# A change to a kernel

A Trainium2 kernel in raw Bass. Each change is traced through the code before it is run; then its result is given, and at the end why.

## The inputs

From the reference program:

~~~python
kernel_name = 'mk_gnn_ffn_d1_gnn_r32_b0f516'
~~~

The reference program's inputs, by name, type and shape:

~~~text
x: float32 [3125, 256]
src: int32 [53125]
dst: int32 [53125]
L0_gnn_Wq: float32 [256, 256]
L0_gnn_bq: float32 [256]
L0_gnn_Wk: float32 [256, 256]
L0_gnn_bk: float32 [256]
L0_gnn_Wv: float32 [256, 256]
L0_gnn_bv: float32 [256]
L0_gnn_Wskip: float32 [256, 256]
L0_gnn_bskip: float32 [256]
L0_gnn_ln1_g: float32 [256]
L0_gnn_ln1_b: float32 [256]
L0_gnn_W1: float32 [256, 1024]
L0_gnn_b1: float32 [1024]
L0_gnn_W2: float32 [1024, 256]
L0_gnn_b2: float32 [256]
L0_gnn_ln2_g: float32 [256]
L0_gnn_ln2_b: float32 [256]
L0_ffn_Wr: float32 [256, 8]
L0_ffn_br: float32 [8]
L0_ffn_W1: float32 [8, 256, 256]
L0_ffn_b1: float32 [8, 256]
L0_ffn_g1: float32 [8, 256]
L0_ffn_be1: float32 [8, 256]
L0_ffn_m1: float32 [8, 256]
L0_ffn_v1: float32 [8, 256]
L0_ffn_W2: float32 [8, 256, 256]
L0_ffn_b2: float32 [8, 256]
L0_ffn_g2: float32 [8, 256]
L0_ffn_be2: float32 [8, 256]
L0_ffn_m2: float32 [8, 256]
L0_ffn_v2: float32 [8, 256]
L0_ffn_Wo: float32 [8, 256, 256]
L0_ffn_bo: float32 [8, 256]
~~~

## The kernel

This version passes the check below. Parts that the changes do not touch are left out, as marked.

~~~python
from contextlib import ExitStack
import concourse.bass as bass
from concourse import mybir
F32 = mybir.dt.float32
BF16 = mybir.dt.bfloat16
F32R = mybir.dt.float32r
I32 = mybir.dt.int32
ALU = mybir.AluOpType
ACT = mybir.ActivationFunctionType
AX = mybir.AxisListType
P = 128
N, HID, E = 3125, 256, 53125
H, D = 4, 64
FF = 4 * HID
NB, BP = 25, 125
KC = HID // P
# ... lines 17 to 19 left out
TG, TP = 2, TILES // 2
# ... lines 21 to 23 left out
SG, SP_ = 2, STEPS // 2
# ... lines 25 to 28 left out
HW_ = D + 1
HALFW = H * HW_
# ... lines 31 to 36 left out
NQ, NA, NO = 4, 2, 4
GU = 5
G = NB // GU
GN = GU * BP
HALF = (GN + 1) // 2
HALVES = [(0, HALF), (HALF, GN)]
NE = 8
GNP = GN + 1
HALF_P = HALF + HALF % 2
HALVES_P = [(0, HALF_P), (HALF_P, GNP)]
# ... lines 47 to 50 left out
def held(eng, turn):
    eng.sem_inc(turn, 1)
def project(nc, ctx, io, keep):
    c = ExitStack()
    with c:
        def sb(name, shape, dt=F32):
            return c.enter_context(nc.sbuf_tensor(name, shape, dt))
        def pb(name, shape):
            return c.enter_context(nc.psum_tensor(name, shape, F32))
        def sem(name):
            return ctx.enter_context(nc.semaphore(name))
        xs = sb("xs", [BP, NB, HID])
# ... lines 63 to 86 left out
        before = sb("before", [TP, TG, NB])
# ... lines 88 to 91 left out
        first = sb("first", [NB, 1])
# ... lines 93 to 107 left out
        psT = [pb(f"psT{b}", [P, 512]) for b in range(2)]
# ... lines 109 to 117 left out
        s_xn, s_tr, s_xt, s_pr = sem("s_xn"), sem("s_tr"), sem("s_xt"), sem("s_pr")
# ... lines 119 to 132 left out
        NR = 4
# ... lines 134 to 259 left out
        def _(pe):
            pe.wait_ge(s_w, 64)
            def rows(t, n):
                pe.wait_ge(s_xn, t + 1)
                for k in range(KC):
                    last = nc.tensor.transpose(psT[n % 2][:, k * BP:(k + 1) * BP], xn[:, n, k * P:(k + 1) * P],
                                               ident[0:BP, 0:BP])
                last.then_inc(s_tr, 1)
            def products(t, b, fresh):
# ... lines 269 to 271 left out
                for w, ps in ((wqk, psW[b][0]), (wvs, psW[b][1])):
                    for k in range(KC):
                        last = nc.tensor.matmul(ps[0:BP, :], xnT[:, b, k, :], w[:, k, :], start=(k == 0), stop=(k == KC - 1))
                last.then_inc(s_pr, 1)
            def at(i, j):
# ... lines 277 to 279 left out
                if is_place(i, j, 3):
                    pe.wait_ge(s_tab, 7)
                    for g in range(TG):
                        last = nc.tensor.matmul(psX[0][0:NB, 0:1], before[:, g, :], ones[0:TP, 0:1],
# ... lines 284 to 302 left out
            for k, ps in ((0, psT[0]), (1, psT[1]), (2, psW[1][1])):
                for l in range(LT):
                    for g in range(SG):
                        at = l * STEPS + g * SP_
                        last = nc.tensor.matmul(ps[0:1, at:at + SP_], mins[:, k, l, g:g + 1], ident[0:SP_, 0:SP_],
# ... lines 308 to 310 left out
        def _(dve):
# ... lines 312 to 359 left out
            def rows(t, n, fresh):
                b = n % 2
                dve.wait_ge(s_pr, t + 1)
                if not fresh:
                    dve.wait_ge(s_r1, t - 1)
                    if b == 0:
                        dve.wait_ge(s_kvo[0], 8 * t)
                        dve.wait_ge(s_reso[0], 8 * t)
                    else:
                        dve.wait_ge(s_kvo[1], 8 * t - 8)
                        dve.wait_ge(s_reso[1], 8 * t - 8)
                nc.vector.tensor_tensor(rest[:, b, :], psW[b][1][0:BP, HID:2 * HID], xn[:, n, :], ALU.add).then_inc(s_rest, 1)
                nc.vector.tensor_tensor(q32[:, b, :], psW[b][0][0:BP, 0:HID], bqk[:, 0:HID], ALU.add).then_inc(s_q, 1)
                nc.vector.tensor_tensor(kvst[:, b, HALFW:HALFW + HID], psW[b][0][0:BP, HID:2 * HID], bqk[:, HID:2 * HID], ALU.add)
                nc.vector.tensor_tensor(kvst[:, b, 0:HALFW].rearrange("p (h e) -> p h e", h=H)[:, :, 0:D],
                                        psW[b][1][0:BP, 0:HID].rearrange("p (h d) -> p h d", h=H),
                                        bvs[:, 0:HID].rearrange("p (h d) -> p h d", h=H), ALU.add)
                dve.wait_ge(s_rest, t + 1)
                nc.vector.tensor_tensor(resst[:, b, :], rest[:, b, :], bvs[:, HID:2 * HID], ALU.add).then_inc(s_row, 1)
# ... lines 379 to 427 left out
def attend(nc, ctx, io, keep):
    c = ExitStack()
    with c:
        def sb(name, shape, dt=F32):
            return c.enter_context(nc.sbuf_tensor(name, shape, dt))
        def pb(name, shape):
            return c.enter_context(nc.psum_tensor(name, shape, F32))
        def sem(name):
            return ctx.enter_context(nc.semaphore(name))
# ... lines 437 to 472 left out
        s_turn = [sem("s_turn_sp"), sem("s_turn_pool"), sem("s_turn_pe")]
# ... lines 474 to 493 left out
        def live(i, j, fresh, lag=0):
# ... lines 495 to 519 left out
        def _(pool):
            def at(i, j, fresh):
# ... lines 522 to 525 left out
                if j % CP == 0:
# ... lines 527 to 531 left out
                    nc.gpsimd.tensor_copy(idx[:, par, :], keep["srcI"][:, bass.ds(W * cc, W)]).then_inc(s_idx, 1)
# ... lines 533 to 550 left out
        def _(act):
            def at(i, j, fresh):
                m = CR * i + j // CP - 1
                jj = j % CP
                if staged(i, j, fresh):
                    if jj == 0:
                        act.wait_ge(s_mp, NT * m + T_IN)
                        nc.scalar.activation(nrow[:, 0:P], psM[0:R, P:2 * P], ACT.Copy).then_inc(s_nrow, 1)
# ... lines 559 to 564 left out
                if live(i, j, fresh, PV_LAG):
# ... lines 566 to 568 left out
                    for k in range(LT if shared(i, j) is False else 1):
                        for h in range(H):
                            row = ring[:, LT * (sj % CP) + k, sj // CP, h * HW_:(h + 1) * HW_]
                            last = nc.scalar.activation(row[:, 0:D], row[:, 0:D], ACT.Copy, scale=row[:, D:HW_])
                    last.then_inc(s_pv, 1)
            walk(act, at)
        @block.tensor
        def _(pe):
            def expand(i, j, fresh):
# ... lines 578 to 583 left out
                for k in range(LT):
                    w = LT * jj + k
                    for part in range(3):
                        last = nc.tensor.matmul(psQ[j % NQ][:, k * HID:(k + 1) * HID], ohT[par][:, w * P:(w + 1) * P],
                                                q3[:, part, bass.ds(blk, 1), :].rearrange("p a d -> p (a d)"),
                                                start=(part == 0), stop=(part == 2))
                last.then_inc(s_qe, 1)
            def rest(i, j, fresh):
# ... lines 592 to 594 left out
                if live(i, j, fresh, SUM_LAG):
# ... lines 596 to 603 left out
                    for k in range(LT):
                        last = nc.tensor.matmul(psA[sj % NA][0:BP, 0:HALFW], oh[:, sj % NO, k, :],
                                                ring[:, LT * (sj % CP) + k, sj // CP, :], start=(k == 0), stop=(k == LT - 1))
                    last.then_inc(s_agg, 1)
# ... lines 608 to 647 left out
        def _(dve):
# ... lines 649 to 652 left out
            def build(turn, cc, q):
# ... lines 654 to 656 left out
                nc.vector.tensor_scalar(noh[:, q:q + 1], ohT[q % 2][:, 0:1], -1.0, 1.0, ALU.mult, ALU.add).then_inc(s_noh, 1)
            build(0, 0, 0)
            def maximum(i, j, part):
# ... lines 660 to 665 left out
                if at == (0, 0):
                    dve.wait_ge(s_alpha, CP * m + CP)
                    nc.vector.tensor_tensor(alm[:, :, :], alpha[:, mpar, :, :],
                                            valN[:, bass.ds(W * m, W)].unsqueeze(1).broadcast_to([P, H, W]), ALU.add).then_inc(s_mv, 1)
                if at == (1, 0):
                    dve.wait_ge(s_mp, mp + T_IN)
                    dve.wait_ge(s_nrow, m + 1)
                    nc.vector.tensor_tensor_scan(out=F1[:, :], data0=nrow[:, 0:P], data1=psM[0:R, 0:P], initial=NEG,
                                                 op0=ALU.add, op1=ALU.max).then_inc(s_mv, 1)
# ... lines 675 to 677 left out
                if at == (2, 1):
                    seen(V_TAIL)
                    nc.vector.tensor_tensor_scan(out=carry[:, :, :].rearrange("p h w -> p (h w)"),
                                                 data0=keep["fwd"][:, bass.ds(m, 1), :, :].rearrange("p c h w -> p (c h w)"),
                                                 data1=tails[:, :, :].rearrange("p h w -> p (h w)"),
                                                 initial=NEG, op0=ALU.add, op1=ALU.max).then_inc(s_mv, 1)
# ... lines 684 to 689 left out
                if at == (3, 1):
                    seen(V_CIN)
                    nc.vector.tensor_tensor_scan(out=F2[:, :], data0=nrow[:, 0:P], data1=psM[0:R, 0:P], initial=cin[:, 0:1],
                                                 op0=ALU.add, op1=ALU.max).then_inc(s_mv, 1)
                if at == (3, 2):
                    seen(V_F2)
                    nc.vector.tensor_tensor_scan(out=B1[:, ::-1], data0=nrow[:, 1:P + 1][:, ::-1], data1=F2[:, ::-1], initial=NEG,
                                                 op0=ALU.add, op1=ALU.max).then_inc(s_mv, 1)
# ... lines 698 to 700 left out
                if at == (4, 1):
                    seen(V_HEAD)
                    nc.vector.tensor_tensor_scan(out=back[:, :, :].rearrange("p h w -> p (h w)")[:, ::-1],
                                                 data0=keep["bwd"][:, bass.ds(m, 1), :, :].rearrange("p c h w -> p (c h w)"),
                                                 data1=heads[:, :, :].rearrange("p h w -> p (h w)")[:, ::-1],
                                                 initial=NEG, op0=ALU.add, op1=ALU.max).then_inc(s_mv, 1)
                if at == (4, 2):
                    seen(V_BACK)
                    nc.vector.tensor_tensor(iv[:, :, :], back[:, :, 1:W + 1],
                                            keep["nxt"][:, bass.ds(m, 1), :].broadcast_to([1, H, W]), ALU.add).then_inc(s_mv, 1)
                    nc.vector.tensor_tensor(fd[:, :], tails[:, :, 0], back[:, :, 0], ALU.subtract).then_inc(s_mv, 1)
                if at == (5, 0):
# ... lines 713 to 715 left out
                    nc.vector.tensor_scalar(oh0[:, :], iotaF[0:1, 0:BP], dstR[0:1, bass.ds(W * m, 1)], None,
# ... lines 717 to 719 left out
                if at == (5, 1):
                    seen(V_BIN)
                    nc.vector.tensor_tensor_scan(out=Gm[:, ::-1], data0=nrow[:, 1:P + 1][:, ::-1], data1=F2[:, ::-1],
                                                 initial=bin_[:, 0:1], op0=ALU.add, op1=ALU.max).then_inc(s_mv, 1)
                if at == (6, 0):
                    dve.wait_ge(s_mp, mp + T_OUT)
                    nc.vector.tensor_tensor(dif[:, :, :], alm[:, :, :], psM[:, 256:256 + R].rearrange("p (h w) -> p h w", h=H),
                                            ALU.subtract).then_inc(s_mv, 1)
                if at == (7, 0):
                    dve.wait_ge(s_mp, mp + T_FAC)
                    at_noh = (j // CP - 1) % CR
                    nc.vector.tensor_scalar(fac[:, :], psM[0:BP, 400:400 + H], noh[:, at_noh:at_noh + 1], None,
                                            ALU.add).then_inc(s_mv, 1)
            def at(i, j, fresh):
# ... lines 734 to 736 left out
                if live(i, j, fresh, ADD_LAG):
                    b = step - ADD_LAG
                    blk = nc.vector.value_load(brow[0:1, bass.ds(b, 1)], min_val=0, max_val=NB - 1)
# ... lines 740 to 756 left out
                if live(i, j, fresh, SUM_LAG - 1):
# ... lines 758 to 761 left out
                    nc.vector.tensor_tensor(oh[:, sj % NO, :, :], iotaF[:, 0:BP].unsqueeze(1).broadcast_to([P, LT, BP]),
                                            dstR[:, bass.ds(LT * bo, LT)].unsqueeze(2).broadcast_to([P, LT, BP]),
# ... lines 764 to 768 left out
                if live(i, j, fresh, ADD_LAG):
# ... lines 770 to 775 left out
                    row = acc[:, bass.ds(blk, 1), :].rearrange("p a d -> p (a d)")
                    nc.vector.tensor_tensor(row, row, psA[sj % NA][0:BP, 0:HALFW], ALU.add).then_inc(s_acc, 1)
                if now:
                    maximum(i, j, 2)
                if live(i, j, fresh):
                    dve.wait_ge(s_prod, step + 1)
                    nc.vector.tensor_reduce(alpha[:, q % 2, :, LT * jj:LT * jj + LT].rearrange("p h w -> p w h"),
                                            prod[:, j % 2, :].rearrange("p (k h d) -> p k h d", k=LT, h=H), AX.X, ALU.add
                                            ).then_inc(s_alpha, 1)
                if (j - ADD_LAG + 1) % CP == 0 and live(i, j, fresh, ADD_LAG - 1):
                    br = step - ADD_LAG + 1
                    m = CR * i + (j - ADD_LAG + 1) // CP
                    blk = nc.vector.value_load(brow[0:1, bass.ds(br, 1)], min_val=0, max_val=NB - 1)
# ... lines 789 to 791 left out
                    row = acc[:, bass.ds(blk, 1), :].rearrange("p a (h e) -> p (a h) e", h=H)
                    nc.vector.tensor_tensor(row, row, fac[:, :].unsqueeze(2).broadcast_to([BP, H, HW_]), ALU.mult).then_inc(s_resc, 1)
            walk(dve, at)
def mlp(nc, ctx, io, keep):
    c = ExitStack()
    with c:
        def sb(name, shape, dt=F32):
            return c.enter_context(nc.sbuf_tensor(name, shape, dt))
        def pb(name, shape):
            return c.enter_context(nc.psum_tensor(name, shape, F32))
        def sem(name):
            return ctx.enter_context(nc.semaphore(name))
        ident, acc, mv3 = keep["ident"], keep["acc"], keep["mv3"]
        FC = FF // P
# ... lines 806 to 811 stand in the diff
        be1 = sb("be1", [BP, HID])
        b2b = sb("b2b", [BP, HID])
        g2b = sb("g2b", [BP, HID])
        be2 = sb("be2", [BP, HID])
        rec = sb("recden", [BP, NB, H])
        den = sb("den", [BP, NB, H])
        res = sb("resin", [BP, GU, HID])
        xin = sb("xin", [BP, GU, HID])
# ... lines 820 to 827 stand in the diff
        rs = sb("rs1", [BP, 3, GU])
        mh = sb("mh1", [BP, GU])
        st2 = sb("st2", [BP, GU, 6])
        prm = sb("prm", [NP, 8, P])
        vf = sb("vf", [P, 2, 16])
        mhv = sb("mhv", [P, 2, 16])
        hv = sb("hv", [NP, 2, P])
        tmp = sb("tmp", [NP, 2, P])
        sc = sb("sc", [NP, 4, P])
        mv2 = sb("mv2", [BP, GU, 2])
        mvs = sb("mvs", [BP, GU, 2])
        psT = [pb(f"psT2{b}", [P, 512]) for b in range(2)]
        psF = [pb(f"psF{b}", [P, 512]) for b in range(3)]
        psO = [pb(f"psO{b}", [P, 512]) for b in range(2)]
        psB = pb("psB", [P, 512])
        s_w1, s_w2, s_row, s_half = sem("m_w1"), sem("m_w2"), sem("m_row"), sem("m_half")
        s_res, s_xin = sem("m_res"), sem("m_xin")
# ... lines 845 to 857 stand in the diff
        block = c.enter_context(nc.Block())
        @block.sync
        def _(sp):
            def group(g, fresh):
                if not fresh:
                    sp.wait_ge(s_resu, g)
                sp.dma_start(res[:, :, :], res_v[:, bass.ds(g, 1), :, :].rearrange("p g u d -> p (g u) d")).then_inc(s_res, 16)
                if not fresh:
                    sp.wait_ge(s_xinu, g)
                sp.dma_start(xin[:, :, :], x_v[:, bass.ds(g, 1), :, :].rearrange("p g u d -> p (g u) d")).then_inc(s_xin, 16)
            group(0, True)
            for k, a in enumerate(("v1", "v2")):
                sp.dma_start(vf[:, k, :], io["L0_ffn_" + a].rearrange("e (a b) -> (e a) b", b=16)).then_inc(s_vf, 16)
            for t, a in ((g1b, "ln1_g"), (be1, "ln1_b"), (b2b, "b2"), (g2b, "ln2_g"), (be2, "ln2_b")):
                sp.dma_start(t[:, :], io["L0_gnn_" + a].partition_broadcast(BP)).then_inc(s_row, 16)
            sp.dma_start(b1r[:, :], io["L0_gnn_b1"].rearrange("(c p) -> c p", p=P)).then_inc(s_row, 16)
            sp.dma_start(w1[:, :, :], io["L0_gnn_W1"].rearrange("(k p) n -> p k n", p=P)).then_inc(s_w1, 16)
            sp.dma_start(w2[:, :, :], io["L0_gnn_W2"].rearrange("(k p) n -> p k n", p=P)).then_inc(s_w2, 16)
            for k, a in enumerate(("b1", "g1", "be1", "m1", "b2", "g2", "be2", "m2")):
# ... lines 877 to 881 left out
            def store(g):
                sp.wait_ge(s_xinu, g + 1)
                sp.dma_start(x1_v[:, bass.ds(g, 1), :, :].rearrange("p g u d -> p (g u) d"),
                             x1[:, bass.ds(GU * g, GU), :]).then_inc(s_x1o, 16)
            with sp.Fori(1, G) as g:
                group(g, False)
                store(g - 1)
            store(G - 1)
            sp.wait_ge(s_x1o, 16 * G)
        @block.gpsimd
# ... lines 892 to 898 stand in the diff
                nc.gpsimd.tensor_scalar(ve[:, k, :], m[:, :, 1], LN_EPS, None, ALU.add).then_inc(s_v, 1)
                pool.wait_ge(s_v, g + 1)
                nc.gpsimd.tensor_tensor(rs[:, k, :] if out is None else out, ve[:, k, :], mh[:, :], ALU.pow).then_inc(s_r, 1)
# ... lines 902 to 981 stand in the diff
            nc.vector.tensor_scalar(den[:, :, :], wide[:, :, :, D], 1e-16, None, ALU.add).then_inc(s_den, 1)
            dve.wait_ge(s_den, 1)
            nc.vector.reciprocal(rec[:, :, :], den[:, :, :]).then_inc(s_den, 1)
            dve.wait_ge(s_den, 2)
            def rows(t):
                return t[:, :].unsqueeze(1).broadcast_to([BP, GU, HID])
            K1, K2 = 3 * GU, 2 * GU
            def norm1(g, part, fresh):
                if part == 0:
                    for u in range(GU):
                        nc.vector.tensor_tensor(
                            y[:, u, :].rearrange("p (h d) -> p h d", h=H),
                            acc[:, bass.ds(GU * g + u, 1), :].rearrange("p t (h e) -> p (t h) e", h=H)[:, :, 0:D],
                            rec[:, bass.ds(GU * g + u, 1), :].rearrange("p t h -> p (t h)").unsqueeze(2).broadcast_to([BP, H, D]),
                            ALU.mult).then_inc(s_ln1, 1)
                if part == 1:
                    dve.wait_ge(s_res, 16 * g + 16)
                    dve.wait_ge(s_ln1, K1 * g + GU)
                    nc.vector.tensor_tensor(y[:, :, :], y[:, :, :], res[:, :, :], ALU.add).then_inc(s_resu, 1)
                    dve.wait_ge(s_resu, g + 1)
                    for u in range(GU):
                        nc.vector.bn_stats(st[:, u, :], y[:, u, :]).then_inc(s_ln1, 1)
                if part == 2:
                    dve.wait_ge(s_ln1, K1 * g + 2 * GU)
                    held(dve, s_turn[1])
                    for u in range(GU):
                        nc.vector.bn_aggr(mv[:, u, :], st[:, u, :]).then_inc(s_mv1, 1)
                if part == 3:
                    dve.wait_ge(s_mv1, GU * g + GU)
                    if fresh:
                        dve.wait_ge(s_row, 96)
                    for u in range(GU):
                        nc.vector.scalar_tensor_tensor(out=y[:, u, :], in0=y[:, u, :], scalar=mv[:, u, 0:1], in1=g1b[:, :],
                                                       op0=ALU.subtract, op1=ALU.mult).then_inc(s_ln1, 1)
                if part == 4:
                    dve.wait_ge(s_ln1, K1 * g + 3 * GU)
                    dve.wait_ge(s_rs1, g + 1)
                    if not fresh:
                        dve.wait_ge(s_tr, GU * g)
# ... lines 1021 to 1028 stand in the diff
            def added(g, u):
                if u == 0:
                    dve.wait_ge(s_hb, g + 1)
                dve.wait_ge(s_fo, GU * g + u + 1)
                nc.vector.tensor_tensor(z[:, u, :], psO[u % 2][0:BP, 0:HID],
                                        x1[:, bass.ds(GU * g + u, 1), :].rearrange("p t d -> p (t d)"), ALU.add).then_inc(s_y, 1)
                if u == 1:
                    dve.wait_ge(s_xin, 16 * g + 16)
                    nc.vector.tensor_tensor(xin[:, :, :], xin[:, :, :], rows(be2), ALU.add).then_inc(s_xb, 1)
                if u >= 1:
                    statistics(g, u - 1)
            def norm2(g):
                statistics(g, GU - 1)
                dve.wait_ge(s_ln2, K2 * g + GU)
                held(dve, s_turn[1])
                for u in range(GU):
                    nc.vector.bn_aggr(mv2[:, u, :], st2[:, u, :]).then_inc(s_mv2, 1)
                dve.wait_ge(s_mv2, GU * g + GU)
                for u in range(GU):
                    nc.vector.scalar_tensor_tensor(out=z[:, u, :], in0=z[:, u, :], scalar=mv2[:, u, 0:1], in1=g2b[:, :],
                                                   op0=ALU.subtract, op1=ALU.mult).then_inc(s_ln2, 1)
                dve.wait_ge(s_rs2, g + 1)
                dve.wait_ge(s_xb, g + 1)
                dve.wait_ge(s_ln2, K2 * g + 2 * GU)
                for u in range(GU):
                    last = nc.vector.scalar_tensor_tensor(
                        out=x1[:, bass.ds(GU * g + u, 1), :].rearrange("p t d -> p (t d)"), in0=z[:, u, :],
                        scalar=rs[:, 1, u:u + 1], in1=xin[:, u, :], op0=ALU.mult, op1=ALU.add)
                last.then_inc(s_xinu, 1)
                dve.wait_ge(s_xinu, g + 1)
                held(dve, s_turn[1])
                for u in range(GU):
                    nc.vector.bn_stats(st2[:, u, :], x1[:, bass.ds(GU * g + u, 1), :].rearrange("p t d -> p (t d)")).then_inc(s_st3, 1)
                dve.wait_ge(s_st3, GU * g + GU)
                held(dve, s_turn[1])
                for u in range(GU):
# ... lines 1065 to 1074 stand in the diff
                nc.vector.tensor_tensor(sc[:, 2 * l, :], prm[:, 4 * l + 1, :], hv[:, l, :], ALU.mult).then_inc(s_sc, 1)
                nc.vector.tensor_tensor(tmp[:, l, :], prm[:, 4 * l, :], prm[:, 4 * l + 3, :], ALU.subtract).then_inc(s_sc, 1)
            dve.wait_ge(s_sc, 4)
            for l in range(2):
                nc.vector.tensor_tensor(tmp[:, l, :], tmp[:, l, :], sc[:, 2 * l, :], ALU.mult).then_inc(s_tm, 1)
            dve.wait_ge(s_tm, 2)
            for l in range(2):
                nc.vector.tensor_tensor(sc[:, 2 * l + 1, :], tmp[:, l, :], prm[:, 4 * l + 2, :], ALU.add).then_inc(s_sc, 1)
# ... lines 1083 to 1092 stand in the diff
                added(G - 1, u)
                nc.vector.tensor_scalar(keep["xg"][:, u, :], x1[:, u, :], mv3[:, u, 0:1], keep["rs3"][:, u:u + 1],
                                        ALU.subtract, ALU.mult).then_inc(s_xg0, 1)
            norm2(G - 1)
def experts(nc, ctx, io, keep):
    c = ExitStack()
    with c:
        def sb(name, shape, dt=F32):
            return c.enter_context(nc.sbuf_tensor(name, shape, dt))
        def pb(name, shape):
            return c.enter_context(nc.psum_tensor(name, shape, F32))
        def sem(name):
            return ctx.enter_context(nc.semaphore(name))
        ident, mv3, rs3, scT = keep["ident"], keep["mv3"], keep["rs3"], keep["scT"]
        wh = [sb(f"wh{l}", [P, NE, KC, HID], F32R) for l in range(3)]
        wl = [sb(f"wl{l}", [P, NE, KC, HID], F32R) for l in range(3)]
        we = sb("we", [P, 2, 3, KC, HID])
        wr = sb("wr", [P, KC, NE])
        wrh = sb("wrh", [P, KC, NE], F32R)
        wrl = sb("wrl", [P, KC, NE], F32R)
# ... lines 1113 to 1116 left out
        xf = sb("xf", [P, 2, KC, BP])
        xh = sb("xh", [P, KC, GNP], F32R)
        xl = sb("xl", [P, KC, GNP], F32R)
# ... lines 1120 to 1124 left out
        wT = sb("wT", [NE, GN])
        hf = sb("hf", [P, 4, HALF_P])
        h1h = sb("h1h", [P, 2, KC, GNP], F32R)
        h1l = sb("h1l", [P, 2, KC, GNP], F32R)
        h2h = sb("h2h", [P, 2, KC, GNP], F32R)
        h2l = sb("h2l", [P, 2, KC, GNP], F32R)
        o = sb("o", [BP, GU, HID])
        psT = pb("psT3", [P, 512])
        psF = [pb(f"psF3{b}", [P, 512]) for b in range(4)]
        psO = [pb(f"psO3{b}", [P, 512]) for b in range(3)]
        s_wr, s_pad, s_wh, s_wl, s_wrs = sem("e_wr"), sem("e_pad"), sem("e_wh"), sem("e_wl"), sem("e_wrs")
        s_xh, s_xl, s_rh, s_rl = sem("e_xh"), sem("e_xl"), sem("e_rh"), sem("e_rl")
        s_we, s_xgl, s_xrl = [sem("e_we0"), sem("e_we1")], sem("e_xgl"), sem("e_xrl")
        s_xg, s_tr, s_xT, s_lg = sem("e_xg"), sem("e_tr"), sem("e_xT"), sem("e_lg")
        s_sx, s_ex, s_wt, s_wtp, s_wT = sem("e_sx"), sem("e_ex"), sem("e_wt"), sem("e_wtp"), sem("e_wT")
        s_sm, s_tm = sem("e_sm"), sem("e_tm")
        s_turn = sem("e_turn_pool")
        s_f, s_r, s_l3, s_cb, s_out = sem("e_f"), sem("e_r"), sem("e_l3"), sem("e_cb"), sem("e_out")
        x1_v = io["x1"].rearrange("(g u p) d -> p g u d", p=BP, u=GU)
# ... lines 1144 to 1147 left out
        parts = [(m, a, b) for m in range(KC) for a, b in HALVES_P]
        IT = GU * (NE + 1)
        def in_turn(g, job, columns, thirds, last_group):
            for q, (layer, e) in enumerate(jobs):
                if layer == 2 and 1 <= e < NE - 1:
                    thirds(e - 1)
                    if q == NJ - 2 and not last_group:
                        columns(g + 1, 1)
# ... lines 1156 to 1158 left out
                if q >= NJ - 3 and not last_group:
                    columns(g + 1, (0, 2, 3)[q - (NJ - 3)])
            thirds(NE - 2)
            if not last_group:
                columns(g + 1, 4)
# ... lines 1164 to 1166 left out
        def _(sp):
            def load(g, to, s):
                sp.dma_start(to[:, :, :], x1_v[:, bass.ds(g, 1), :, :].rearrange("p g u d -> p (g u) d")).then_inc(s, 16)
            def weights(e):
                if e >= 2:
                    sp.wait_ge(s_wl, 3 * e - 3)
                for l, a in enumerate(("W1", "W2", "Wo")):
# ... lines 1174 to 1180 left out
            sp.wait_ge(s_tr, GU)
# ... lines 1182 to 1184 left out
            def group(g, left):
# ... lines 1186 to 1188 left out
                if left >= 2:
                    sp.wait_ge(s_tr, GU * g + 2 * GU)
                    load(g + 2, xg, s_xgl)
                sp.wait_ge(s_cb, IT * g + IT)
                sp.dma_start(out_v[:, bass.ds(g, 1), :, :].rearrange("p g u d -> p (g u) d"), o[:, :, :]).then_inc(s_out, 16)
# ... lines 1194 to 1197 left out
            sp.wait_ge(s_out, 16 * G)
        @block.gpsimd
        def _(pool):
            nc.gpsimd.memset(xf[:, 0, 0, 0:2], 0.0).then_inc(s_pad, 1)
            pool.wait_ge(s_pad, 1)
            for t in (xh, xl):
                nc.gpsimd.tensor_copy(t[:, :, GN:GNP], xf[:, 0, 0:1, 0:2].rearrange("p a n -> p n a")).then_inc(s_pad, 1)
            def columns(g, u):
                pool.wait_ge(s_xh, GU * g + u + 1)
                held(pool, s_turn)
                nc.gpsimd.tensor_tensor(xl[:, :, u * BP:(u + 1) * BP], xf[:, u % 2, :, :], xh[:, :, u * BP:(u + 1) * BP],
                                        ALU.subtract).then_inc(s_xl, 1)
            def group(g, last_group):
                def job(q):
                    layer, e = jobs[q]
                    for n, (m, a, b) in enumerate(parts):
# ... lines 1214 to 1217 left out
                        nc.gpsimd.tensor_tensor(low, hf[:, n, 0:b - a], high, ALU.subtract).then_inc(s_rl, 1)
# ... lines 1219 to 1225 left out
        def _(act):
            def columns(g, u, fresh=False):
                act.wait_ge(s_tr, GU * g + u + 1)
                if not (fresh and u < 2):
                    act.wait_ge(s_xl, GU * g + u - 1)
                nc.scalar.activation(xf[:, u % 2, :, :], psT[:, 0:KC * BP].rearrange("p (k n) -> p k n", k=KC),
                                     ACT.Copy).then_inc(s_xT, 1)
# ... lines 1233 to 1235 left out
            def group(g, fresh, last_group):
                def job(q):
# ... lines 1238 to 1241 left out
                    for n, (m, a, b) in enumerate(parts):
# ... lines 1243 to 1245 left out
                        nc.scalar.activation(hf[:, n, 0:b - a], psF[n][:, 0:b - a], ACT.Relu,
                                             bias=scT[:, 2 * layer - 1, col + m:col + m + 1],
# ... lines 1248 to 1257 left out
        def _(pe):
            def columns(g, u):
                if not (isinstance(g, int) and g == 0):
                    pe.wait_ge(s_xg, g)
                if u == 0:
                    if not (isinstance(g, int) and g == 0):
                        pe.wait_ge(s_wT, 2 * g)
                else:
                    pe.wait_ge(s_xT, GU * g + u)
                for k in range(KC):
                    last = nc.tensor.transpose(psT[:, k * BP:(k + 1) * BP], xg[:, u, k * P:(k + 1) * P],
                                               ident[0:BP, 0:BP])
                last.then_inc(s_tr, 1)
            def split_product(out, ws, xs, first=True, last=True):
                n = [(k, i) for k in range(KC) for i in ((1, 0), (0, 1), (0, 0))]
                n.sort(key=lambda ki: ki[1] == (0, 0))
                for at, (k, (iw, ix)) in enumerate(n):
                    mm = nc.tensor.matmul(out, ws(k)[iw], xs(k)[ix], start=(at == 0), stop=(at == len(n) - 1))
                return mm
            def router(g):
                pe.wait_ge(s_xT, GU * g + GU)
                pe.wait_ge(s_xl, GU * g + GU)
                for u in range(GU):
                    c0, c1 = u * BP, (u + 1) * BP
                    last = split_product(psT[0:BP, 400 + u * NE:400 + (u + 1) * NE],
                                         lambda k: (xh[:, k, c0:c1], xl[:, k, c0:c1]), lambda k: (wrh[:, k, :], wrl[:, k, :]))
                last.then_inc(s_lg, 1)
            def weights(g, part):
# ... lines 1286 to 1289 left out
                for n, u in enumerate(((0, 1, 2), (3, 4))[part]):
                    last = nc.tensor.transpose(psT[0:NE, n * BP:(n + 1) * BP], wt[:, u, :], ident[0:BP, 0:BP])
                last.then_inc(s_wtp, 1)
# ... lines 1293 to 1301 left out
            def third(g, e):
                q = jobs.index((2, e))
                pe.wait_ge(s_rl, JF * NJ * g + JF * q + JF)
                if isinstance(g, int) and g == 0:
                    pe.wait_ge(s_wl, 3 * e + 3)
                for u in range(GU):
                    n = GU * (e + 1) + u
                    c0, c1 = u * BP, (u + 1) * BP
# ... lines 1310 to 1312 left out
            def group(g, fresh, last_group):
                def job(q):
# ... lines 1315 to 1317 left out
                    if fresh:
                        pe.wait_ge(s_wl, 3 * e + layer)
# ... lines 1320 to 1342 left out
        def _(dve):
            def normal(g):
                dve.wait_ge(s_xgl, 16 * g)
                for u in range(GU):
                    last = nc.vector.tensor_scalar(xg[:, u, :], xg[:, u, :],
                                                   mv3[:, bass.ds(GU * g + u, 1), 0:1].rearrange("p t s -> p (t s)"),
                                                   rs3[:, bass.ds(GU * g + u, 1)], ALU.subtract, ALU.mult)
                last.then_inc(s_xg, 1)
            def logits(g):
                dve.wait_ge(s_lg, g + 1)
                nc.vector.tensor_tensor(lg[:, :, :], psT[0:BP, 400:400 + GU * NE].rearrange("p (u e) -> p u e", u=GU),
                                        br[:, :].unsqueeze(1).broadcast_to([BP, GU, NE]), ALU.add).then_inc(s_sx, 1)
# ... lines 1355 to 1357 left out
                nc.vector.tensor_tensor(lg[:, :, :], lg[:, :, :], mx[:, :].unsqueeze(2).broadcast_to([BP, GU, NE]),
                                        ALU.subtract).then_inc(s_sx, 1)
            def softmax(g):
                dve.wait_ge(s_ex, g + 1)
                nc.vector.tensor_reduce(sm[:, :], ex[:, :, :], AX.X, ALU.add).then_inc(s_sm, 1)
# ... lines 1363 to 1367 left out
            def transposed(g, part):
                dve.wait_ge(s_wtp, 2 * g + part + 1)
                a, b = (0, 3 * BP) if part == 0 else (3 * BP, GN)
                nc.vector.tensor_copy(wT[:, a:b], psT[0:NE, 0:b - a]).then_inc(s_wT, 1)
            def columns(g, u):
                dve.wait_ge(s_xT, GU * g + u + 1)
                nc.vector.tensor_copy(xh[:, :, u * BP:(u + 1) * BP], xf[:, u % 2, :, :]).then_inc(s_xh, 1)
            def sums(g, e):
# ... lines 1376 to 1379 left out
                for u in range(GU):
# ... lines 1381 to 1383 left out
                    if e < 0:
                        nc.vector.tensor_tensor(o[:, u, :], ps, xres[:, u, :], ALU.add).then_inc(s_cb, 1)
                    else:
                        dve.wait_ge(s_cb, IT * g + n + 1 - GU)
                        nc.vector.scalar_tensor_tensor(out=o[:, u, :], in0=ps, scalar=wt[:, u, e:e + 1], in1=o[:, u, :],
                                                       op0=ALU.mult, op1=ALU.add).then_inc(s_cb, 1)
# ... lines 1390 to 1430 left out
def build(nc, io):
    io = dict(io)
    io["kv"] = nc.dram_tensor("kv_rows", [N, KVW], F32, kind="Internal").ap()
    io["roots"] = nc.dram_tensor("variance_roots", [2, NE * HID], F32, kind="Internal").ap()
    io["x1"] = nc.dram_tensor("after_graph_layer", [N, HID], F32, kind="Internal").ap()
    io["res"] = nc.dram_tensor("residual", [N, HID], F32, kind="Internal").ap()
    io["rec"] = nc.dram_tensor("tile_records", [TILES, 3 * TL], F32, kind="Internal").ap()
    io["drel"] = nc.dram_tensor("step_destinations", [STEPS, TL], BF16, kind="Internal").ap()
    with ExitStack() as ctx:
        keep = {}
        def sb(stack, name, shape, dt=F32):
            keep[name] = stack.enter_context(nc.sbuf_tensor("k_" + name, shape, dt))
# ... lines 1443 to 1469 left out
def kernel(**inputs):
# ... lines 1471 to 1476 left out
    for name in _INS:
        a = _np.ascontiguousarray(inputs[name])
        arrays[f"in_{name}"] = a
        io[name] = nc.dram_tensor(f"in_{name}", a.shape, _mybir.dt.from_np(a.dtype), kind="ExternalInput").ap()
    io["out"] = nc.dram_tensor("out_0", (N, HID), _mybir.dt.float32, kind="ExternalOutput").ap()
# ... lines 1482 to 1484 left out
~~~

## The check

Each version is built for the chip and then run in the instruction-level simulator with its race detector on. The run must end, and the outputs must be finite and agree with the reference within bounds. A version can fail by a data race, a semaphore race, a deadlock, NaN or inf, wrong values, a read of memory that it has not written, or a refusal by the build. The simulator fills memory that was never written with NaN and refuses most reads of bytes that still belong to an earlier tile.

## Change 1, to the kernel above

~~~diff
--- before.py
+++ after.py
@@ -806,6 +806,8 @@
         x1 = sb("x1", [BP, NB, HID])
         w1 = sb("w1", [P, KC, FF])
         w2 = sb("w2", [P, FC, HID])
+        w1h, w1l = sb("w1h", [P, KC, FF], F32R), sb("w1l", [P, KC, FF], F32R)
+        w2h, w2l = sb("w2h", [P, FC, HID], F32R), sb("w2l", [P, FC, HID], F32R)
         b1r = sb("b1r", [FC, P])
         b1c = sb("b1c", [P, FC])
         g1b = sb("g1b", [BP, HID])
@@ -820,8 +822,10 @@
         y = sb("y", [BP, GU, HID])
         z = sb("z", [BP, GU, HID])
         h = sb("h", [BP, GU, HID])
-        hT = sb("hT", [P, KC, GN])
-        gT = sb("gT", [P, FC, GN])
+        hf = sb("hfT", [P, 2, KC, BP])
+        hh, hl = sb("hTh", [P, KC, GNP], F32R), sb("hTl", [P, KC, GNP], F32R)
+        gf = sb("gf", [P, 4, HALF_P])
+        gh, gl = sb("gTh", [P, FC, GNP], F32R), sb("gTl", [P, FC, GNP], F32R)
         st = sb("st1", [BP, GU, 6])
         mv = sb("mv1", [BP, GU, 2])
         ve = sb("ve1", [BP, 3, GU])
@@ -845,13 +849,17 @@
         s_den, s_resu, s_xinu = sem("m_den"), sem("m_resu"), sem("m_xinu")
         s_ln1, s_mv1, s_rs1, s_h, s_hb = sem("m_ln1"), sem("m_mv1"), sem("m_rs1"), sem("m_h"), sem("m_hb")
         s_ve1, s_ve2 = sem("m_ve1"), sem("m_ve2")
-        s_tr, s_hT, s_ff, s_ge, s_fo = sem("m_tr"), sem("m_hT"), sem("m_ff"), sem("m_ge"), sem("m_fo")
+        s_tr, s_hf, s_ff, s_ge, s_fo = sem("m_tr"), sem("m_hf"), sem("m_ff"), sem("m_ge"), sem("m_fo")
         s_y, s_ln2, s_mv2, s_rs2, s_x1, s_mv3 = sem("m_y"), sem("m_ln2"), sem("m_mv2"), sem("m_rs2"), sem("m_x1"), sem("m_mv3")
         s_turn = [sem("m_turn_pool"), sem("m_turn_dve")]
         s_mvs, s_ve3, s_rs3, s_xb, s_xg0 = sem("m_mvs"), sem("m_ve3"), sem("m_rs3"), sem("m_xb"), sem("m_xg0")
         s_prm, s_vf, s_vs, s_hv, s_hvd, s_hvl = sem("m_prm"), sem("m_vf"), sem("m_vs"), sem("m_hv"), sem("m_hvd"), sem("m_hvl")
         s_sc, s_tm, s_scp, s_scT = sem("m_sc"), sem("m_tm"), sem("m_scp"), sem("m_scT")
         s_bt, s_bc, s_st3, s_x1o = sem("m_bt"), sem("m_bc"), sem("m_st3"), sem("m_x1o")
+        s_wh, s_wl, s_hh, s_hl, s_gh, s_gl = sem("m_wh"), sem("m_wl"), sem("m_hh"), sem("m_hl"), sem("m_gh"), sem("m_gl")
+        results = [(n, m, a, b) for n, (m, (a, b)) in enumerate((m, ab) for m in range(FC) for ab in HALVES_P)]
+        MEAN_AT = 5
+        NR = 2 * FC
         res_v = io["res"].rearrange("(g u p) d -> p g u d", p=BP, u=GU)
         x_v = io["x"].rearrange("(g u p) d -> p g u d", p=BP, u=GU)
         x1_v = io["x1"].rearrange("(g u p) d -> p g u d", p=BP, u=GU)
@@ -892,7 +900,23 @@
         def _(pool):
             nc.gpsimd.memset(mh[:, :], -0.5).then_inc(s_half, 1)
             nc.gpsimd.memset(mhv[:, :, :], -0.5).then_inc(s_half, 1)
-            pool.wait_ge(s_half, 2)
+            nc.gpsimd.memset(hf[:, 0, 0, 0:2], 0.0).then_inc(s_half, 1)
+            pool.wait_ge(s_half, 3)
+            for t in (hh, hl):
+                nc.gpsimd.tensor_copy(t[:, :, GN:GNP], hf[:, 0, 0:1, 0:2].rearrange("p a n -> p n a")).then_inc(s_half, 1)
+            pool.wait_ge(s_w1, 16)
+            nc.gpsimd.tensor_copy(w1h[:, :, :], w1[:, :, :]).then_inc(s_wh, 1)
+            def columns(g):
+                for u in range(GU):
+                    pool.wait_ge(s_hh, GU * g + u + 1)
+                    held(pool, s_turn[0])
+                    nc.gpsimd.tensor_tensor(hl[:, :, u * BP:(u + 1) * BP], hf[:, u % 2, :, :], hh[:, :, u * BP:(u + 1) * BP],
+                                            ALU.subtract).then_inc(s_hl, 1)
+            def lows(g, some):
+                for n, m, a, b in some:
+                    pool.wait_ge(s_gh, NR * g + n + 1)
+                    held(pool, s_turn[0])
+                    nc.gpsimd.tensor_tensor(gl[:, m, a:b], gf[:, n % 4, 0:b - a], gh[:, m, a:b], ALU.subtract).then_inc(s_gl, 1)
             def root(g, k, m, s_m, s_v, s_r, out=None):
                 pool.wait_ge(s_m, GU * g + GU)
                 held(pool, s_turn[0])
@@ -902,80 +926,98 @@
             def root3(g):
                 root(g, 2, mvs, s_mvs, s_ve3, s_rs3, keep["rs3"][:, bass.ds(GU * g, GU)])
             root(0, 0, mv, s_mv1, s_ve1, s_rs1)
+            pool.wait_ge(s_wh, 1)
+            nc.gpsimd.tensor_tensor(w1l[:, :, :], w1[:, :, :], w1h[:, :, :], ALU.subtract).then_inc(s_wl, 1)
+            columns(0)
             pool.wait_ge(s_vf, 32)
             nc.gpsimd.tensor_scalar(vf[:, :, :], vf[:, :, :], BN_EPS, None, ALU.add).then_inc(s_vs, 1)
             pool.wait_ge(s_vs, 1)
             nc.gpsimd.tensor_tensor(vf[:, :, :], vf[:, :, :], mhv[:, :, :], ALU.pow).then_inc(s_hv, 1)
             with pool.Fori(0, G - 1) as g:
+                lows(g, results[:MEAN_AT + 1])
                 root(g + 1, 0, mv, s_mv1, s_ve1, s_rs1)
+                lows(g, results[MEAN_AT + 1:])
+                columns(g + 1)
                 root(g, 1, mv2, s_mv2, s_ve2, s_rs2)
                 root3(g)
+            lows(G - 1, results)
             root(G - 1, 1, mv2, s_mv2, s_ve2, s_rs2)
             root3(G - 1)
         @block.scalar
         def _(act):
-            def columns(g):
+            def columns(g, fresh=False):
                 for u in range(GU):
                     act.wait_ge(s_tr, GU * g + u + 1)
-                    nc.scalar.activation(hT[:, :, u * BP:(u + 1) * BP],
-                                         psT[u % 2][:, 0:KC * BP].rearrange("p (k n) -> p k n", k=KC), ACT.Copy).then_inc(s_hT, 1)
+                    if not (fresh and u < 2):
+                        act.wait_ge(s_hl, GU * g + u - 1)
+                    nc.scalar.activation(hf[:, u % 2, :, :], psT[u % 2][:, 0:KC * BP].rearrange("p (k n) -> p k n", k=KC),
+                                         ACT.Copy).then_inc(s_hf, 1)
             def gelu(g, fresh):
-                if not fresh:
-                    act.wait_ge(s_fo, GU * g)
-                for n, (m, (a, b)) in enumerate((m, ab) for m in range(FC) for ab in HALVES):
-                    act.wait_ge(s_ff, 2 * FC * g + n + 1)
-                    nc.scalar.activation(gT[:, m, a:b], psF[n % 3][:, 0:b - a], ACT.Gelu, bias=b1c[:, m:m + 1]).then_inc(s_ge, 1)
-            columns(0)
+                for n, m, a, b in results:
+                    act.wait_ge(s_ff, NR * g + n + 1)
+                    if not (fresh and n < 4):
+                        act.wait_ge(s_gl, NR * g + n - 3)
+                    nc.scalar.activation(gf[:, n % 4, 0:b - a], psF[n % 3][:, 0:b - a], ACT.Gelu, bias=b1c[:, m:m + 1]).then_inc(s_ge, 1)
+            act.wait_ge(s_half, 5)
+            columns(0, True)
             act.wait_ge(s_bc, 1)
             gelu(0, True)
-            with act.Fori(1, G) as g:
-                columns(g)
+            columns(1)
+            with act.Fori(1, G - 1) as g:
                 gelu(g, False)
+                columns(g + 1)
+            gelu(G - 1, False)
         @block.tensor
         def _(pe):
             def columns(g, fresh):
                 for u in range(GU):
                     pe.wait_ge(s_h, GU * g + u + 1)
                     if not (fresh and u < 2):
-                        pe.wait_ge(s_hT, GU * g + max(u - 1, 0))
+                        pe.wait_ge(s_hf, GU * g + max(u - 1, 0))
                     for k in range(KC):
                         last = nc.tensor.transpose(psT[u % 2][:, k * BP:(k + 1) * BP], h[:, u, k * P:(k + 1) * P],
                                                    ident[0:BP, 0:BP])
                     last.then_inc(s_tr, 1)
+            def split_product(out, chunks, ws, xs):
+                n = [(k, i) for i in ((1, 0), (0, 1), (0, 0)) for k in range(chunks)]
+                for at, (k, (iw, ix)) in enumerate(n):
+                    mm = nc.tensor.matmul(out, ws(k)[iw], xs(k)[ix], start=(at == 0), stop=(at == len(n) - 1))
+                return mm
             def first(g, fresh):
-                pe.wait_ge(s_hT, GU * g + GU)
-                for n, (m, (a, b)) in enumerate((m, ab) for m in range(FC) for ab in HALVES):
+                pe.wait_ge(s_hl, GU * g + GU)
+                for n, m, a, b in results:
                     if not (fresh and n < 3):
-                        pe.wait_ge(s_ge, 2 * FC * g + n - 2)
-                    for k in range(KC):
-                        last = nc.tensor.matmul(psF[n % 3][:, 0:b - a], w1[:, k, m * P:(m + 1) * P], hT[:, k, a:b],
-                                                start=(k == 0), stop=(k == KC - 1))
-                    last.then_inc(s_ff, 1)
+                        pe.wait_ge(s_ge, NR * g + n - 2)
+                    split_product(psF[n % 3][:, 0:b - a], KC,
+                                  lambda k: (w1h[:, k, m * P:(m + 1) * P], w1l[:, k, m * P:(m + 1) * P]),
+                                  lambda k: (hh[:, k, a:b], hl[:, k, a:b])).then_inc(s_ff, 1)
             def second(g, fresh):
-                pe.wait_ge(s_ge, 2 * FC * g + 2 * FC)
+                pe.wait_ge(s_gl, NR * g + NR)
                 for u in range(GU):
+                    c0, c1 = u * BP, (u + 1) * BP
                     if not (fresh and u < 2):
                         pe.wait_ge(s_y, GU * g + max(u - 1, 0))
-                    for m in range(FC):
-                        last = nc.tensor.matmul(psO[u % 2][0:BP, 0:HID], gT[:, m, u * BP:(u + 1) * BP], w2[:, m, :],
-                                                start=(m == 0), stop=(m == FC - 1))
-                    last.then_inc(s_fo, 1)
+                    split_product(psO[u % 2][0:BP, 0:HID], FC, lambda k: (gh[:, k, c0:c1], gl[:, k, c0:c1]),
+                                  lambda k: (w2h[:, k, :], w2l[:, k, :])).then_inc(s_fo, 1)
             pe.wait_ge(s_row, 96)
             nc.tensor.transpose(psB[:, 0:FC], b1r[:, :], ident[0:FC, 0:FC]).then_inc(s_bt, 1)
             columns(0, True)
-            pe.wait_ge(s_w1, 16)
+            pe.wait_ge(s_wl, 1)
             first(0, True)
-            pe.wait_ge(s_w2, 16)
+            pe.wait_ge(s_wl, 2)
             pe.wait_ge(s_bc, 1)
             pe.wait_ge(s_sc, 6)
             for k in range(4):
                 last = nc.tensor.transpose(psB[:, 64 + k * NP:64 + (k + 1) * NP], sc[:, k, :], ident[0:NP, 0:NP])
             last.then_inc(s_scp, 1)
+            columns(1, False)
             second(0, True)
-            with pe.Fori(1, G) as g:
-                columns(g, False)
+            with pe.Fori(1, G - 1) as g:
                 first(g, False)
+                columns(g + 1, False)
                 second(g, False)
+            first(G - 1, False)
+            second(G - 1, False)
         @block.vector
         def _(dve):
             wide = acc[:, :, :].rearrange("p t (h e) -> p t h e", h=H)
@@ -1021,8 +1063,9 @@
                     for u in range(GU):
                         nc.vector.scalar_tensor_tensor(out=h[:, u, :], in0=y[:, u, :], scalar=rs[:, 0, u:u + 1], in1=be1[:, :],
                                                        op0=ALU.mult, op1=ALU.add).then_inc(s_h, 1)
-                    dve.wait_ge(s_h, GU * g + GU)
-                    nc.vector.tensor_tensor(x1[:, bass.ds(GU * g, GU), :], h[:, :, :], rows(b2b), ALU.add).then_inc(s_hb, 1)
+            def with_bias(g):
+                dve.wait_ge(s_h, GU * g + GU)
+                nc.vector.tensor_tensor(x1[:, bass.ds(GU * g, GU), :], h[:, :, :], rows(b2b), ALU.add).then_inc(s_hb, 1)
             def statistics(g, u):
                 dve.wait_ge(s_y, GU * g + u + 1)
                 nc.vector.bn_stats(st2[:, u, :], z[:, u, :]).then_inc(s_ln2, 1)
@@ -1065,10 +1108,25 @@
                     nc.vector.bn_aggr(mvs[:, u, :], st2[:, u, :]).then_inc(s_mvs, 1)
                 dve.wait_ge(s_mvs, GU * g + GU)
                 nc.vector.tensor_copy(mv3[:, bass.ds(GU * g, GU), :], mvs[:, :, :]).then_inc(s_mv3, 1)
+            def columns(g):
+                for u in range(GU):
+                    dve.wait_ge(s_hf, GU * g + u + 1)
+                    nc.vector.tensor_copy(hh[:, :, u * BP:(u + 1) * BP], hf[:, u % 2, :, :]).then_inc(s_hh, 1)
+            def highs(g, some):
+                for n, m, a, b in some:
+                    dve.wait_ge(s_ge, NR * g + n + 1)
+                    nc.vector.tensor_copy(gh[:, m, a:b], gf[:, n % 4, 0:b - a]).then_inc(s_gh, 1)
             for part in range(5):
                 norm1(0, part, True)
+            columns(0)
             dve.wait_ge(s_bt, 1)
             nc.vector.tensor_copy(b1c[:, :], psB[:, 0:FC]).then_inc(s_bc, 1)
+            with_bias(0)
+            dve.wait_ge(s_w2, 16)
+            nc.vector.tensor_copy(w2h[:, :, :], w2[:, :, :]).then_inc(s_wh, 1)
+            dve.wait_ge(s_wh, 2)
+            dve.wait_ge(s_wl, 1)
+            nc.vector.tensor_tensor(w2l[:, :, :], w2[:, :, :], w2h[:, :, :], ALU.subtract).then_inc(s_wl, 1)
             dve.wait_ge(s_prm, 128)
             dve.wait_ge(s_hvl, 16)
             for l in range(2):
@@ -1083,10 +1141,23 @@
             dve.wait_ge(s_scp, 1)
             nc.vector.tensor_copy(keep["scT"][:, :, :], psB[:, 64:64 + 4 * NP].rearrange("p (k n) -> p k n", k=4)).then_inc(s_scT, 1)
             with dve.Fori(0, G - 1) as g:
-                for u in range(GU):
-                    norm1(g + 1, u, False)
+                highs(g, results[:2])
+                norm1(g + 1, 0, False)
+                highs(g, results[2:4])
+                norm1(g + 1, 1, False)
+                highs(g, results[4:MEAN_AT + 1])
+                norm1(g + 1, 2, False)
+                norm1(g + 1, 3, False)
+                highs(g, results[MEAN_AT + 1:10])
+                norm1(g + 1, 4, False)
+                highs(g, results[10:])
+                columns(g + 1)
+                added(g, 0)
+                with_bias(g + 1)
+                for u in range(1, GU):
                     added(g, u)
                 norm2(g)
+            highs(G - 1, results)
             dve.wait_ge(s_rs3, 1)
             dve.wait_ge(s_mv3, 1)
             for u in range(GU):
~~~

### Trace

1. Hunks in order, mlp only.
   - SBUF gains `w1h, w1l, w2h, w2l` in F32R.
   - `hT` becomes the fp32 ring `hf` (2 slots) plus `hh, hl` [P,2,626]. `gT` becomes the ring `gf` (4 slots of 314) plus `gh, gl` [P,8,626].
   - `s_hT` becomes `s_hf`. New semaphores are `s_wh, s_wl, s_hh, s_hl, s_gh, s_gl`. `results` has 16 entries, NR = 16, MEAN_AT = 5.
   - Pool gains a pad memset and copies, the w1 split, `columns` and `lows`.
   - ScalarE writes `hf` and `gf` and waits on `s_hl` and `s_gl`.
   - PE uses `split_product` into `psF` and `psO`, and columns of g+1 move ahead of `second(g)`.
   - VectorE moves the bias into `with_bias`, gains `columns` and `highs`, splits w2, and reorders its loop.

2. Does the added SBUF fit?
   - x1 25600, w1 and w2 16384, four splits 32768: 74752.
   - b1r 512, b1c 32, five [BP,256] rows 5120, rec and den 800, res and xin 10240, y, z, h 15360: 106816.
   - hf 2000, hh and hl 10016, gf 5024, gh and gl 40064: 163920.
   - Small statistics are about 500. prm 4096, vf and mhv 256, and with NP = 16 hv and tmp 2048 and sc 2048: about 172900.
   - Of the kept tensors, acc is 26000, xg 5120, ident about 512 and the rest about 1 KiB: about 205 KB, against about 208 KiB usable by the Trainium skill's SBUF page.
   - Which other kept tensors are alive stands in left-out lines, so the total is not final. The printed part fits with about 7 KiB over.

3. Are the new operands legal and written first?
   - `hf[:, 0, 0, 0:2]` is zeroed, and `pool.wait_ge(s_half, 3)` holds the copies of column 625 into `hh` and `hl`. The shapes [P,2,1] match on both sides. `act.wait_ge(s_half, 5)` keeps ScalarE from overwriting slot 0 before the two pad copies have read it.
   - HALVES_P is (0,314) and (314,626), widths 314 and 312, each inside one bank. The pad column passes through the matmul, Gelu, `highs` and `lows`, so `gh` and `gl` are written over all 626 columns.
   - Pool operands are all SBUF: `w1`, `w1h`, `hf`, `hh`, `gf`, `gh`. VectorE's copies into F32R also read SBUF.

4. `s_wh` is raised by two engines: Pool with `w1h`, VectorE with `w2h`. Can VectorE's increment meet `pool.wait_ge(s_wh, 1)`?
   - VectorE reaches the `w2h` copy only after `norm1(0, 4, True)`, which has `dve.wait_ge(s_rs1, g + 1)`.
   - Pool raises `s_rs1` in `root(0, 0, ...)`, issued after the `w1h` copy. Each Q7 core does its share of one instruction before the next, and completion needs all eight cores, so the root's completion follows that of the copy.
   - For `s_wl`, VectorE itself waits for 1 before raising it to 2, so PE's waits for 1 and 2 each have one meaning. Closed by `dve.wait_ge(s_wl, 1)` and the `s_rs1` wait.

5. `columns(0)` by hand.
   - PE transposes u=0 and u=1. ScalarE copies to hf slots 0 and 1 (`s_hf` = 2). VectorE's `columns(0)` writes `hh` (`s_hh` = 2). Pool writes `hl` (`s_hl` = 2).
   - For u=2 ScalarE waits for `s_hl` ≥ 1, which means that slot 0 has been subtracted. The subtraction itself waited for `s_hh`, so both readers are done. The last, u=4, waits for 3.
   - Pool comes here after `root(0, 0, ...)` and `w1l`; `w1l` itself needs only `s_wh` and w1. Nothing in the chain waits for a later step, so all five columns finish and `s_hl` = 5.

6. `first(0, True)` on PE, after `s_wl` ≥ 1 and `s_hl` ≥ 5.
   - n=0, 1, 2 run freely. From n=3 the wait is `pe.wait_ge(s_ge, NR * g + n - 2)`: n=3 needs 1, n=6 needs 4, n=7 needs 5, n=15 needs 13.
   - ScalarE in `gelu(0, True)`, after `s_bc`, runs n=0..3 with no ring wait, giving `s_ge` = 4. For n=4 it has `act.wait_ge(s_gl, NR * g + n - 3)`, which needs `s_gl` ≥ 1.

7. Who raises `s_gl` to 1? Pool's `lows(0, results[:6])`, first trip of its loop, after `pool.wait_ge(s_gh, NR * g + n + 1)` with value 1. Who raises `s_gh`? Only `highs` on VectorE, and its first call is `highs(g, results[:2])` at the head of `with dve.Fori(0, G - 1) as g:`.

8. Can VectorE reach that loop while PE is still in `first(0)`?
   - Its program before the loop is the `den` and `rec` arithmetic, `norm1(0, ...)`, `columns(0)`, the `b1c` copy, `with_bias(0)`, the w2 split, the `prm` arithmetic, then `dve.wait_ge(s_scp, 1)` and the `scT` copy.
   - `s_scp` is raised once, by PE: `last.then_inc(s_scp, 1)` on the four transposes of `sc`.
   - PE's order is `first(0, True)`, `pe.wait_ge(s_wl, 2)`, `pe.wait_ge(s_bc, 1)`, `pe.wait_ge(s_sc, 6)`, then those transposes. They stand behind all sixteen results of `first(0)`.

9. The cycle therefore closes:
   - PE at n=7 waits for `s_ge` = 5.
   - ScalarE at n=4 waits for `s_gl` = 1.
   - Pool at n=0 waits for `s_gh` = 1.
   - VectorE waits for `s_scp` = 1.
   - PE would raise `s_scp` only after n=15.

   Before the change ScalarE wrote `gT` directly, and its only waits were `s_ff` and, after the first group, `s_fo`. PE could finish `first(0)` without VectorE's loop. The four-slot ring made `first(0)` depend on it.

10. Could something let four slots suffice? Sixteen results against four `gf` slots and three `psF` banks allow at most seven results before a high part is needed. The `fresh and n < 4` exemption covers only the first four. No other `highs` call precedes the loop; the last is `highs(G - 1, results)` after it. The pre-loop VectorE waits are all printed at this point. The stall is on every schedule.

11. The remaining places, briefly.
   - The w2 split waits for w2 (`s_w2` 16) and `s_wh` 2, so its operands are written.
   - PE's `s_sc` ≥ 6 is reachable by VectorE before its stall, so that wait is not the obstacle.
   - The loop body's `with_bias(g + 1)` and `added(g, 0)` are never reached.
   - No unordered access shows up on the path to the stall: `psF` reuse is guarded by `s_ge`, `psT` by `s_hf`, `hf` by `s_hl`.

12. Weighing. Space is not fully countable but appears to fit, and the two-engine weight semaphores are ordered. The certain fault is the four-engine cycle in group 0 through `s_ge`, `s_gl`, `s_gh` and `s_scp`. The forecast is that the run stops there, with PE in its eighth result of `first(0)`.

Verdict before the run: it deadlocks (chance of passing: 3 in 100).

### Result

The version deadlocked.

~~~text
DeadlockException: Deadlock detected!
simulate(): machine quiescent with 42 timeline(s) still parked — deadlock:
  core 0 I-10720: parked on SemWait { wait: SyncWait { sync_type: semaphore, id: 206, ant_name: Some("m_scp"), wait_mode: sem_ge_imm, wait_value: Some(1), wait_reg: None }, receive_overhead_ns: 7 }
  core 0 I-9291: parked on SemWait { wait: SyncWait { sync_type: semaphore, id: 172, ant_name: Some("m_xinu"), wait_mode: sem_ge_reg, wait_value: None, wait_reg: Some("SP_SP___fori_9279_i_snap_9282") }, receive_overhead_ns: 0 }
  core 0 I-9359: parked on SemWait { wait: SyncWait { sync_type: semaphore, id: 216, ant_name: Some("m_gh"), wait_mode: sem_ge_reg, wait_value: None, wait_reg: Some("Pool_tmp_9356") }, receive_overhead_ns: 8 }
  core 0 I-9577: parked on SemWait { wait: SyncWait { sync_type: semaphore, id: 217, ant_name: Some("m_gl"), wait_mode: sem_ge_imm, wait_value: Some(1), wait_reg: None }, receive_overhead_ns: 8 }
  core 0 I-9871: parked on SemWait { wait: SyncWait { sync_type: semaphore, id: 183, ant_name: Some("m_ge"), wait_mode: sem_ge_imm, wait_value: Some(5), wait_reg: None }, receive_overhead_ns: 29 }
[cut]
~~~

## Trying a fix

Step 9 names this cycle. In the cut message, `m_scp` at 1 is VectorE's wait, `m_gh` (register count) Pool's, `m_gl` at 1 ScalarE's and `m_ge` at 5 PE's. PE must transpose `sc` before `first(0, True)`, which no longer finishes without VectorE's loop.

~~~diff
--- before.py
+++ after.py
@@ -1004,6 +1004,4 @@
             columns(0, True)
             pe.wait_ge(s_wl, 1)
-            first(0, True)
-            pe.wait_ge(s_wl, 2)
             pe.wait_ge(s_bc, 1)
             pe.wait_ge(s_sc, 6)
@@ -1011,4 +1009,6 @@
                 last = nc.tensor.transpose(psB[:, 64 + k * NP:64 + (k + 1) * NP], sc[:, k, :], ident[0:NP, 0:NP])
             last.then_inc(s_scp, 1)
+            first(0, True)
+            pe.wait_ge(s_wl, 2)
             columns(1, False)
             second(0, True)
~~~

VectorE reached its `s_scp` wait in the failed run, so all six `s_sc` increments come without `first(0)`. With `s_scp` raised first, VectorE enters its loop and `highs` feeds `lows`. In the loop, `MEAN_AT` splits both Pool's and VectorE's work after six results, and `columns(g + 1)` follows the last high part on VectorE and the last low part on Pool. The wait on `s_bc` still guards `psB`. The remaining risk is a race or numerical fault behind the stall, which the stall hid. Chance of passing: 85 in 100.

The patched version passed the check.

The run confirms that the new order ends the stall and that nothing it hid fails the check; the patched version was not run on a chip. The patch cures the fault and keeps the whole change. It gives up an overlap: `first(0, True)` now stands behind the w2 load and split and the `sc` arithmetic. "PE must transpose `sc` before `first(0, True)`" is too strong: moving VectorE's `s_scp` wait and `scT` copy behind its loop also breaks the cycle.

## Why change 1 failed

The deciding rule comes from the code: each engine runs its program in order, so an increment that stands behind a wait cannot help to meet that wait. A chip would hang as well; the Trainium skill's page on debugging hangs names unsatisfiable semaphore waits as a cause. The old kernel had the same `s_scp` order, but its `gelu(0, True)` wrote full-size `gT` and drained `psF` without VectorE's loop.

The trace in hindsight. Steps 6 to 9 decided it, and they hold, except that step 9's list of ScalarE's old waits is that of `gelu` alone: ScalarE also waited for `s_tr` and `s_bc`, which for group 0 are met without VectorE's loop.

Step 2's total rested on left-out kept tensors; its NP = 16 plays no part in the bytes of `hv`, `tmp` and `sc`, where NP is the partition dimension. The version ran in the simulator, so it was built and space was not the obstacle. Step 11's statement that the loop body's `with_bias(g + 1)` and `added(g, 0)` are never reached is borne out by the wait parked on `m_scp`, which stands before the loop. Step 4's ordering of the two engines on `s_wh` stands unchanged in the patched version; its pass settles it for the checker only.

To carry over. When a full-size buffer becomes a short ring whose slots another engine must drain, walk each engine's code before its loop: the drain must not stand behind a wait that can be met only after more results than the ring and its PSUM banks hold.
